# Graph network: edge-message max aggregation, relational convolution layers, and normalisation

A Trainium2 kernel in raw Bass, and a series of changes to it. Each change is traced through the code, then its result is given.

The kernel builds the tables `p_tab` and `q_tab` from the node features, then `edge_sweep` walks GROUPS groups of four 128-edge tiles, with gpsimd gathering rows, the sync engine filling rings, and the tensor, scalar and vector engines working as a software pipeline. The vector engine merges 16-column windows into `acc` by maximum and into `cnt` by addition, at bases read from `base_i`. Column statistics of `acc` are then taken, and the next block normalises `acc` with them, adds `x` and applies a layer norm in chunks of 512 nodes with two ring slots. `conv_sweep` and `node_update` repeat for each convolution layer, and a last layer norm writes `out`. Semaphore counts, in the pipelined loops derived from the step number and the slot, order producers and readers inside a block.

## The inputs

The reference program's inputs, by name, type and shape:

~~~text
x: float32 [6250, 128]
src: int32 [106250]
dst: int32 [106250]
edge_type_8: int32 [106250]
L0_gnn_W1: float32 [256, 128]
L0_gnn_b1: float32 [128]
L0_gnn_W2: float32 [128, 128]
L0_gnn_b2: float32 [128]
L0_gnn_gamma: float32 [128]
L0_gnn_beta: float32 [128]
L1_gnn_W1: float32 [8, 128, 128]
L1_gnn_root1: float32 [128, 128]
L1_gnn_b1: float32 [128]
L1_gnn_W2: float32 [8, 128, 128]
L1_gnn_root2: float32 [128, 128]
L1_gnn_b2: float32 [128]
L1_gnn_W3: float32 [8, 128, 128]
L1_gnn_root3: float32 [128, 128]
L1_gnn_b3: float32 [128]
L1_gnn_res_w: float32 [128, 128]
L1_gnn_res_b: float32 [128]
~~~

## The kernel

This version passes the check below. Parts that the changes do not touch are left out, as marked.

~~~python
from contextlib import ExitStack, nullcontext
import concourse.bass as bass
from concourse import mybir
ALU = mybir.AluOpType
ACT = mybir.ActivationFunctionType
AX = mybir.AxisListType
F32 = mybir.dt.float32
BF16 = mybir.dt.bfloat16
I32 = mybir.dt.int32
SP, DVE = mybir.EngineType.SP, mybir.EngineType.DVE
P = 128
WINDOW = 16
GROUP = 4
SLOTS = 4
CHUNK = 4 * P
BIG = 2.0 ** 100
SPLIT = 3
EPS = 1e-5
EXP_LIMIT = 30.0
def run_steps(engine, step, count, lag, unroll):
    first = 2 * unroll
    assert lag <= first
    stop = count - count % unroll
    for s in range(first):
        step(s, s % unroll)
    with engine.Fori(first // unroll, stop // unroll) as i:
        for phase in range(unroll):
            step(i * unroll + phase, phase)
    for s in range(stop, count + lag):
        step(s, s % unroll)
def active(s, lag, count):
    return not isinstance(s, int) or 0 <= s - lag < count
def later(s, n):
    return not isinstance(s, int) or s >= n
def build_gnn(nc, x, src, dst, edge_type, w1, b1, w2, b2, gamma, beta, conv_w, conv_root, conv_b, res_w, res_b, out):
    N, D = x.shape
    E = src.shape[0]
    R = conv_w[0].shape[0]
    LAYERS = len(conv_w)
    assert D == P and R * WINDOW == P
    UNIT = P * GROUP * SLOTS
    GROUPS = -(-E // UNIT) * SLOTS
    TILES = GROUPS * GROUP
    BLOCKS = -(-(TILES + GROUP * SLOTS) // P)
    COLS = BLOCKS * P
    CHUNKS = -(-N // CHUNK)
    NP = -(-N // P) * P
    LAST = NP - (CHUNKS - 1) * CHUNK
    assert NP >= N + WINDOW and LAST % P == 0 and CHUNKS % 2 == 1
    PAD_DST = 2 * N
    MAX_STEPS = (N - 1) // WINDOW
    STAT = next(n for n in range(512, 0, -1) if N % n == 0)
    SIDE = 16 * (2 + GROUP)
    def width(c):
        return (LAST if c == CHUNKS - 1 else CHUNK) if isinstance(c, int) else CHUNK
    with ExitStack() as ctx:
        sems = []
        def sb(name, shape, dt=F32):
            return ctx.enter_context(nc.sbuf_tensor(name, shape, dt))
        def sem(name):
            s = ctx.enter_context(nc.semaphore(name))
            sems.append(s)
            return s
        def dram(name, shape, dt=F32):
            return nc.dram_tensor(name, shape, dt).ap()
        p_tab = dram("p_tab", [NP * SPLIT, P], BF16)
        q_tab = dram("q_tab", [NP, P])
        h_tab = dram("h_tab", [NP, P])
        x1_tab = dram("x1_tab", [NP, P])
        rel_tab = dram("rel_tab", [COLS, P], BF16)
        reset_tab = dram("reset_tab", [COLS, P], BF16)
        cnt_tab = dram("cnt_tab", [R * NP])
        inv_tab = dram("inv_tab", [R * NP])
        acc = sb("acc", [P, NP])
        res_buf = sb("res_buf", [P, max(NP, TILES * R)])
        type_hot = res_buf[:, 0:TILES * R].rearrange("p (t r) -> p t r", r=R)
        cnt = sb("cnt", [R, NP])
        ident = sb("ident", [P, P])
        iota_p = sb("iota_p", [P, 1])
# ... lines 80 to 104 left out
        key_rn = sb("key_rn", [P, COLS])
        base_i = sb("base_i", [1, COLS], I32)
        facts = sb("facts", [P, 4])
        norm = sb("norm", [P, 2])
# ... lines 109 to 114 left out
        def carve():
            at = [0]
            def take(shape, dt=F32, parts=P):
# ... lines 118 to 127 left out
                if len(shape) > 1:
                    v = v.rearrange("p (" + " ".join(names) + ") -> p " + " ".join(names),
                                    **{names[k]: shape[k] for k in range(1, len(shape))})
                return v
            return take
        banks = [ctx.enter_context(nc.psum_tensor(f"bank{i}", [P, 512], F32)) for i in range(8)]
        chain = sem("chain")
# ... lines 135 to 139 left out
        stored2 = [sem(f"stored2_{k}") for k in range(2)]
        filled = sem("filled")
        row_landed = [sem(f"row_landed{t}") for t in range(SLOTS * GROUP)]
        side_landed = [sem(f"side_landed{g}") for g in range(SLOTS)]
# ... lines 144 to 151 left out
        def block_end():
# ... lines 153 to 157 left out
            nc.all_engine_barrier()
        def stand(engine):
            engine.sem_inc(stood, 1)
        def linker(engine, semaphore):
            count = [0]
            def link(instruction):
                count[0] += 1
                instruction.then_inc(semaphore, 1)
                engine.wait_ge(semaphore, count[0])
            return link
        take = carve()
# ... lines 169 to 173 left out
        FULL = E // P
        WHOLE = FULL // P
        TAIL = E - FULL * P
        with nc.Block() as block:
            @block.sync
            def _(sp):
                sp.wait_ge(filled, 1)
                for table, edges in ((dst_i, dst), (src_i, src), (type_i, edge_type)):
                    sp.dma_start(table[:, 0:WHOLE, :],
# ... lines 183 to 228 left out
            def _(dve):
# ... lines 230 to 232 left out
                dve.memset(type_i, 0)
                dve.drain().then_inc(filled, 1)
                dve.wait_ge(landed, 16 * 9)
                dve.wait_ge(idx_ready, 1)
# ... lines 237 to 284 left out
            def _(pe):
                pe.wait_ge(hot_ready, 1)
                for k in range(2):
                    last = nc.tensor.transpose(banks[0][0:1, k * P:(k + 1) * P], pair[:, k:k + 1], ident[:, :])
                last.then_inc(z_done, 1)
                pe.wait_ge(hot_ready, 2)
                nc.tensor.matmul(banks[0][:, 0:4], ones_row[0:1, :], facts_row[:, :], start=True, stop=True).then_inc(z_done, 1)
                for n, table in enumerate((src_f, type_f, lasts)):
                    for a in range(BLOCKS):
                        last = nc.tensor.transpose(banks[1 + 2 * n + a // GROUP][:, (a % GROUP) * P:(a % GROUP + 1) * P],
                                                   table[:, a, :], ident[:, :])
                        if a in (GROUP - 1, BLOCKS - 1):
                            last.then_inc(m_done, 1)
# ... lines 298 to 303 left out
        def window_tables(sweeps=None, by_edge=False):
            def guard(engine):
                return engine.If(sweeps > 1) if sweeps is not None else nullcontext()
            with nc.Block() as block:
                @block.sync
                def _(sp):
                    with guard(sp):
                        sp.wait_ge(scan_done, 1)
                        with nc.allow_non_contiguous_dma("rows of 256 bytes"):
                            sp.dma_start(rel_tab.rearrange("(a q) e -> q a e", q=P), rel_bf).then_inc(stored[0], 16)
                        sp.wait_ge(stored[0], 16)
                        stand(sp)
# ... lines 316 to 357 left out
                def _(pe):
                    with guard(pe):
                        pe.wait_ge(hot_ready, 1)
                        for a in range(BLOCKS):
                            nc.tensor.transpose(banks[a // GROUP][:, (a % GROUP) * P:(a % GROUP + 1) * P], rel[:, a, :],
                                                ident[:, :])
                            last = nc.tensor.transpose(banks[2 + a // GROUP][0:1, (a % GROUP) * P:(a % GROUP + 1) * P],
                                                       base_f[:, a:a + 1], ident[:, :])
                        last.then_inc(m_done, 1)
# ... lines 367 to 374 left out
        with nc.Block() as block:
            @block.sync
            def _(sp):
                def step(c, k):
                    if active(c, 0, CHUNKS):
                        n = width(c) // P
                        if later(c, 2):
                            sp.wait_ge(turned, c - 1)
                        if isinstance(c, int) and c == CHUNKS - 1:
                            sp.wait_ge(filled, 1)
                            sp.dma_start(x_ring[0:N - c * CHUNK, k, 0, :], x[c * CHUNK:N, :]).then_inc(landed2[k], 16)
                        else:
# ... lines 387 to 402 left out
            def _(pe):
                def step(c, k):
                    if active(c, 0, CHUNKS):
                        n = width(c) // P
                        pe.wait_ge(landed2[k], (c // 2 + 1) * 16 if isinstance(c, int) else (c - k) * 8 + 16)
                        if later(c, 2):
                            pe.wait_ge(turned_copied, c - 1)
# ... lines 410 to 427 left out
            def _(act):
                def step(c, k):
                    if active(c, 0, CHUNKS):
                        w = width(c)
                        act.wait_ge(turned, c + 1)
                        if later(c, 2):
                            act.wait_ge(z_done, c - 1)
                        nc.scalar.copy(xt[:, k, 0:w], banks[k][:, 0:w]).then_inc(turned_copied, 1)
                    if active(c, 1, CHUNKS):
                        d, j = c - 1, (k + 1) % 2
                        n = width(d) // P
                        act.wait_ge(z_done, d + 1)
                        if later(d, 2):
                            act.wait_ge(stored2[j], (d // 2) * 16 if isinstance(d, int) else (d - j) * 8)
                        nc.scalar.copy(q_rows[:, j, 0:n, :], banks[4 + j][:, 0:n * P].rearrange("p (t d) -> p t d", d=P)).then_inc(z_copied, 1)
                run_steps(act, step, CHUNKS, 1, 2)
            @block.gpsimd
            def _(pool):
                pool.wait_ge(turned, CHUNKS - 2)
                pool.memset(x_ring[:, (CHUNKS - 1) % 2, 0, :], 0.0).then_inc(filled, 1)
            @block.vector
            def _(dve):
                dve.memset(acc[:, :], -BIG)
                dve.memset(cnt[:, :], 0.0)
                def step(c, k):
                    n = width(c) // P
                    left, parts = p_f[:, k, 0:n, :], p_parts[:, k, 0:n, :, :]
                    dve.wait_ge(z_done, c + 1)
                    if later(c, 2):
                        dve.wait_ge(stored[k], (c // 2) * 16 if isinstance(c, int) else (c - k) * 8)
                    link_at = c * 5
                    nc.vector.tensor_tensor(left, banks[2 + k][:, 0:n * P].rearrange("p (t d) -> p t d", d=P),
                                            b1_rows[:, None, :].to_broadcast([P, n, P]), ALU.add).then_inc(chain, 1)
                    dve.wait_ge(chain, link_at + 1)
                    nc.vector.tensor_copy(parts[:, :, 0, :], left).then_inc(chain, 1)
                    dve.wait_ge(chain, link_at + 2)
                    nc.vector.tensor_tensor(left, left, parts[:, :, 0, :], ALU.subtract).then_inc(chain, 1)
                    dve.wait_ge(chain, link_at + 3)
                    nc.vector.tensor_copy(parts[:, :, 1, :], left).then_inc(chain, 1)
                    dve.wait_ge(chain, link_at + 4)
                    nc.vector.tensor_tensor(left, left, parts[:, :, 1, :], ALU.subtract).then_inc(chain, 1)
                    dve.wait_ge(chain, link_at + 5)
                    nc.vector.tensor_copy(parts[:, :, 2, :], left).then_inc(m_done, 1)
                run_steps(dve, step, CHUNKS, 0, 2)
# ... lines 472 to 485 left out
        def gather_rows(pool, table, reader_done):
            def body(i):
                for g in range(SLOTS):
                    pool.wait_ge(idx_ready, i * SLOTS + g + 1)
                    if not isinstance(i, int):
                        pool.wait_ge(reader_done, (i - 1) * SLOTS + g + 1)
                    stand(pool)
                    for t in range(g * GROUP, (g + 1) * GROUP):
                        pool.indirect_dma_start(rows[:, t, :], None, table,
                                                bass.IndirectOffsetOnAxis(ap=idx_stage[:, t:t + 1], axis=0)
                                                ).then_inc(row_landed[t], 16)
            body(0)
            with pool.Fori(1, GROUPS // SLOTS) as i:
                body(i)
        def stage_indices(act, s, k):
            stand(act)
            nc.scalar.copy(idx_stage[:, k * GROUP:(k + 1) * GROUP],
                           src_c[:, bass.ds(s * GROUP, GROUP)]).then_inc(idx_ready, 1)
        def rows_here(pe, s, k, t):
            pe.wait_ge(row_landed[k * GROUP + t], (s // SLOTS + 1) * 16 if isinstance(s, int) else (s - k) * 4 + 16)
        def tile_bases(engine, s):
            _, values = nc.values_load_multi_w_load_instructions(
                base_i[0:1, bass.ds(s * GROUP, GROUP)], engines=[engine], min_val=0, max_val=N,
                skip_runtime_bounds_check_because="the tables hold no base above N")
            return values
        def edge_sweep():
            with nc.Block() as block:
                @block.gpsimd
                def _(pool):
                    gather_rows(pool, q_tab, z_done)
                @block.sync
                def _(sp):
                    def step(s, k):
                        if later(s, SLOTS):
                            sp.wait_ge(scan_done, s - SLOTS + 1)
                        sp.dma_start(rel_ring[:, k, :], rel_flat[None, bass.ds(s * (GROUP * P), GROUP * P)]
                                     .to_broadcast([WINDOW * SPLIT, GROUP * P])).then_inc(side_landed[k], 16)
                        sp.dma_start(reset_ring[:, k, :], reset_flat[None, bass.ds(s * (GROUP * P), GROUP * P)]
                                     .to_broadcast([P, GROUP * P])).then_inc(side_landed[k], 16)
                        for t, b in enumerate(tile_bases(SP, s)):
                            sp.dma_start(p_ring[:, k * GROUP + t, :], p_tab[bass.ds(b * SPLIT, WINDOW * SPLIT), :]
                                         ).then_inc(side_landed[k], 16)
                    run_steps(sp, step, GROUPS, 0, SLOTS)
                def side_here(engine, s, k):
                    engine.wait_ge(side_landed[k], (s // SLOTS + 1) * SIDE if isinstance(s, int) else (s - k) * (SIDE // SLOTS) + SIDE)
                @block.tensor
                def _(pe):
                    def step(s, k):
                        b = k % 2
                        if active(s, 0, GROUPS):
                            side_here(pe, s, k)
                            pe.wait_ge(hot_ready, s + 1)
                            if later(s, 2):
                                pe.wait_ge(g_ready, s - 1)
                            for t in range(GROUP):
# ... lines 541 to 567 left out
                            nc.tensor.matmul(best.rearrange("p (t n) -> p t n", n=WINDOW), big_mat[:, :], select[:, c, :, 0, :], start=True, stop=False,
                                             skip_group_check=True)
                            nc.tensor.matmul(best, negbig_row[:, :], ones_row[0:1, 0:GROUP * WINDOW], start=False,
                                             stop=False, skip_group_check=True)
                            for t in range(GROUP):
                                nc.tensor.matmul(best[:, t * WINDOW:(t + 1) * WINDOW], scanned_t[:, c, t, :],
                                                 select[:, c, t, 0, :], start=False, stop=True, skip_group_check=True)
                                last = nc.tensor.matmul(
                                    banks[6 + c][0:R, (GROUP + t) * WINDOW:(GROUP + t + 1) * WINDOW],
                                    type_now[:, c, t, :], select[:, c, t, 1, :], start=False, stop=True,
                                    skip_group_check=True)
                            last.then_inc(window_done, 1)
                    run_steps(pe, step, GROUPS, 5, SLOTS)
                @block.scalar
                def _(act):
                    nc.scalar.preload_act_table_set("natural_log_exp_and_others")
                    for k in range(SLOTS):
                        stage_indices(act, k, k)
                    def step(s, k):
                        if active(s, 1, GROUPS):
                            b = (k + 1) % 2
                            act.wait_ge(clamp_ready, s)
                            if later(s, 3):
                                act.wait_ge(g_ready, s - 2)
                            now = er[:, b, :]
                            done = (s - 1) * 3
                            nc.scalar.activation(now, zc[:, b, :], ACT.Exp).then_inc(act_chain, 1)
                            act.wait_ge(act_chain, done + 1)
                            nc.scalar.activation(now, now, ACT.Square, bias=1.0).then_inc(act_chain, 1)
                            act.wait_ge(act_chain, done + 2)
                            nc.scalar.activation(now, now, ACT.Ln, bias=1.0).then_inc(act_chain, 1)
# ... lines 599 to 611 left out
                def _(dve):
                    def step(s, k):
# ... lines 614 to 635 left out
                            nc.vector.scalar_tensor_tensor(out=g_t[:, b, :], in0=er[:, b, :], scalar=-0.5, in1=banks[b][:, :],
                                                           op0=ALU.add, op1=ALU.mult).then_inc(g_ready, 1)
                        if active(s, 4, GROUPS):
                            if later(s, 6):
                                dve.wait_ge(window_done, s - 5)
                            first = (s - 4) * GROUP
                            nc.vector.tensor_copy(type_now[:, b, :, :], type_hot[:, bass.ds(first, GROUP), :])
                            nc.vector.tensor_tensor(
                                select[:, b, :, :, :],
                                iota_row[:, None, None, 0:WINDOW].to_broadcast([P, GROUP, 2, WINDOW]),
                                keys[:, bass.ds(first, GROUP), :, None].to_broadcast([P, GROUP, 2, WINDOW]),
                                ALU.is_equal).then_inc(select_ready, 1)
                        if active(s, 6, GROUPS):
                            dve.wait_ge(window_done, s - 5)
                            at = (s - 6) * (2 * GROUP)
                            for t, w in enumerate(tile_bases(DVE, s - 6)):
                                if later(s, 7) or t:
                                    dve.wait_ge(merged, at + 2 * t)
                                nc.vector.tensor_tensor(acc[:, bass.ds(w, WINDOW)], acc[:, bass.ds(w, WINDOW)],
                                                        banks[6 + b][:, t * WINDOW:(t + 1) * WINDOW], ALU.max).then_inc(merged, 1)
                                nc.vector.tensor_tensor(cnt[:, bass.ds(w, WINDOW)], cnt[:, bass.ds(w, WINDOW)],
                                                        banks[6 + b][0:R, (GROUP + t) * WINDOW:(GROUP + t + 1) * WINDOW],
                                                        ALU.add).then_inc(merged, 1)
                    run_steps(dve, step, GROUPS, 6, SLOTS)
            block_end()
        type_now = take([2, GROUP, R])
        sweeps = nc.values_load(passes_i[0:1, 0:1], min_val=1, max_val=P * (MAX_STEPS + 1),
                                skip_runtime_bounds_check_because="the kernel works it out from spans of at most N")
        with nc.Fori(0, sweeps):
            edge_sweep()
            window_tables(sweeps, True)
# ... lines 667 to 669 left out
        mv = take([8])
        spread = take([R * NP // P])
        with nc.Block() as block:
            @block.sync
            def _(sp):
                sp.dma_start(cnt_tab.rearrange("(r n) -> r n", r=R), cnt[:, :]).then_inc(landed2[0], 16)
                sp.wait_ge(landed2[0], 16)
                sp.dma_start(spread, cnt_tab.rearrange("(p n) -> p n", p=P)).then_inc(landed2[1], 16)
                sp.wait_ge(spread_ready, 1)
                sp.dma_start(inv_tab.rearrange("(p n) -> p n", p=P), spread).then_inc(landed3[0], 16)
                sp.wait_ge(landed3[0], 16)
                sp.dma_start(cnt[:, :], inv_tab.rearrange("(r n) -> r n", r=R)).then_inc(landed3[1], 16)
                sp.wait_ge(landed3[1], 16)
            @block.vector
            def _(dve):
                link = linker(dve, chain)
                dve.wait_ge(landed2[1], 16)
                link(nc.vector.tensor_scalar(spread, spread, facts[:, 3:4], 1.0, ALU.mult, ALU.max))
                nc.vector.reciprocal(spread, spread).then_inc(spread_ready, 1)
                nc.vector.memset(acc[:, N:NP], 0.0)
                def part(s, k):
                    here = acc[:, bass.ds(s * STAT, STAT)]
                    at = 2 * s
                    if later(s, 1):
                        dve.wait_ge(scaled, at + s)
                    nc.vector.tensor_scalar(nodes_ok, here, -BIG / 2, None, ALU.is_gt).then_inc(scaled, 1)
                    dve.wait_ge(scaled, at + s + 1)
                    nc.vector.scalar_tensor_tensor(out=here, in0=here, scalar=cols[:, 0:1], in1=nodes_ok, op0=ALU.add,
                                                   op1=ALU.mult).then_inc(scaled, 1)
                    dve.wait_ge(scaled, at + s + 2)
                    nc.vector.bn_stats(stats[:, bass.ds(s, 1), :], here).then_inc(scaled, 1)
                part(0, 0)
                with dve.Fori(1, N // STAT) as i:
                    part(i, 0)
                dve.wait_ge(scaled, 3 * (N // STAT))
# ... lines 705 to 712 left out
            def _(act):
                act.wait_ge(hot_ready, 1)
                nc.scalar.activation(mv[:, 3:4], mv[:, 2:3], ACT.Sqrt).then_inc(z_copied, 1)
                link = linker(act, act_chain)
                link(nc.scalar.copy(w_cur[:, :], w_all[:, 0:R * P]))
                link(nc.scalar.copy(b_cur[:, :], cols[:, 4:5]))
        block_end()
        take = carve()
        y_t = take([2, CHUNK])
        x_rows = take([2, GROUP, P])
        v_rows = take([2, GROUP, P])
        x1_rows = take([2, GROUP, P])
# ... lines 725 to 749 left out
        def half16(c, k):
            return (c // 2) * 16 if isinstance(c, int) else (c - k) * 8
        with nc.Block() as block:
            @block.sync
            def _(sp):
                def step(c, k):
                    if active(c, 0, CHUNKS):
                        if later(c, 2):
                            sp.wait_ge(filled, c - 1)
                        if isinstance(c, int) and c == CHUNKS - 1:
                            sp.wait_ge(spread_ready, 1)
                            sp.dma_start(x_rows[0:N - c * CHUNK, k, 0, :], x[c * CHUNK:N, :]).then_inc(landed2[k], 16)
                        else:
                            sp.dma_start(x_rows[:, k, :, :],
                                         x[bass.ds(c * CHUNK, CHUNK), :].rearrange("(t p) d -> p t d", p=P)).then_inc(landed2[k], 16)
                    if active(c, 2, CHUNKS):
                        d = c - 2
                        n = width(d) // P
                        sp.wait_ge(scaled, d + 1)
                        for table, done in ((h_tab, stored), (x1_tab, stored2)):
                            sp.dma_start(table[bass.ds(d * CHUNK, n * P), :].rearrange("(t p) d -> p t d", p=P),
                                         x1_rows[:, k, 0:n, :]).then_inc(done[k], 16)
                run_steps(sp, step, CHUNKS, 2, 2)
                for k in range(2):
                    sp.wait_ge(stored[k], 16 * ((CHUNKS + 1 - k) // 2))
                    sp.wait_ge(stored2[k], 16 * ((CHUNKS + 1 - k) // 2))
            @block.scalar
            def _(act):
                def step(c, k):
                    if active(c, 0, CHUNKS):
                        w = width(c)
                        if later(c, 2):
                            act.wait_ge(turned, c - 1)
                        nc.scalar.activation(y_t[:, k, 0:w], acc[:, bass.ds(c * CHUNK, w)], ACT.Identity,
                                             bias=norm[:, 1:2], scale=norm[:, 0:1]).then_inc(clamp_ready, 1)
                        act.wait_ge(hot_ready, c + 1)
                        ln_root(act, k, w // P)
                    if active(c, 1, CHUNKS):
# ... lines 788 to 794 left out
                        stand(act)
                        nc.scalar.copy(acc[:, bass.ds(d * CHUNK, w)], banks[4 + j][:, 0:w]).then_inc(z_copied, 1)
                        nc.scalar.activation(res_buf[:, bass.ds(d * CHUNK, w)], banks[6 + j][:, 0:w], ACT.Identity,
                                             bias=cols[:, 3:4]).then_inc(z_copied, 1)
                run_steps(act, step, CHUNKS, 1, 2)
            @block.tensor
            def _(pe):
                def step(c, k):
                    if active(c, 0, CHUNKS):
                        n = width(c) // P
                        pe.wait_ge(clamp_ready, c + 1)
                        if later(c, 2):
                            pe.wait_ge(filled, c - 1)
                        for t in range(n):
                            last = nc.tensor.transpose(banks[k][:, t * P:(t + 1) * P], y_t[:, k, t * P:(t + 1) * P], ident[:, :])
# ... lines 810 to 815 left out
                            pe.wait_ge(turned_copied, d - 1)
                        for t in range(w // P):
                            last = nc.tensor.transpose(banks[2 + j][:, t * P:(t + 1) * P], x1_rows[:, j, t, :], ident[:, :])
                        last.then_inc(m_done, 1)
                        pe.wait_ge(turned_copied, d + 1)
                        if later(d, 2):
                            pe.wait_ge(z_copied, 2 * d - 2)
                        nc.tensor.matmul(banks[4 + j][:, 0:w], root_all[:, 0:P], x1_t[:, j, 0:w], start=True, stop=True)
                        nc.tensor.matmul(banks[6 + j][:, 0:w], resw_sb[:, :], x1_t[:, j, 0:w], start=True, stop=True
                                         ).then_inc(window_done, 1)
                run_steps(pe, step, CHUNKS, 1, 2)
            @block.vector
            def _(dve):
                def step(c, k):
                    n = width(c) // P
                    dve.wait_ge(turned, c + 1)
                    dve.wait_ge(landed2[k], half16(c, k) + 16)
                    if later(c, 2):
                        dve.wait_ge(scaled, c - 1)
                    nc.vector.tensor_tensor(v_rows[:, k, 0:n, :], banks[k][:, 0:n * P].rearrange("p (t d) -> p t d", d=P),
                                            x_rows[:, k, 0:n, :], ALU.add).then_inc(filled, 1)
                    dve.wait_ge(filled, c + 1)
                    ln_stats_of(dve, k, n, c * 3)
                    dve.wait_ge(recip_ready, c + 1)
                    if later(c, 2):
                        dve.wait_ge(stored[k], half16(c, k))
                        dve.wait_ge(stored2[k], half16(c, k))
                        dve.wait_ge(m_done, c - 1)
                    ln_apply(dve, k, n, c * 3 + 3)
                run_steps(dve, step, CHUNKS, 0, 2)
            @block.gpsimd
            def _(pool):
                pool.wait_ge(filled, CHUNKS - 2)
                pool.memset(x_rows[:, (CHUNKS - 1) % 2, 0, :], 0.0).then_inc(spread_ready, 1)
        block_end()
        take = carve()
# ... lines 852 to 855 left out
        def conv_sweep():
            with nc.Block() as block:
                @block.gpsimd
                def _(pool):
                    gather_rows(pool, h_tab, z_done)
                @block.tensor
                def _(pe):
                    def step(s, k):
                        b, c = k % 2, (k + 1) % 2
                        if active(s, 0, GROUPS):
# ... lines 866 to 872 left out
                            last.then_inc(z_done, 1)
                            pe.wait_ge(spread_ready, s + 1)
                            if later(s, 2):
                                pe.wait_ge(scaled, s - 1)
# ... lines 877 to 890 left out
                def _(act):
                    for k in range(SLOTS):
                        stage_indices(act, k, k)
                    def step(s, k):
                        if active(s, 1, GROUPS):
                            c = (k + 1) % 2
                            act.wait_ge(z_done, s)
                            if later(s, 3):
                                act.wait_ge(scaled, s - 2)
                            nc.scalar.copy(z_sb[:, c, :], banks[c][:, :]).then_inc(z_copied, 1)
                            stage_indices(act, s + (SLOTS - 1), (k + SLOTS - 1) % SLOTS)
                    run_steps(act, step, GROUPS, 1, SLOTS)
                @block.vector
                def _(dve):
                    def step(s, k):
                        b = k % 2
                        if active(s, 0, GROUPS):
                            if later(s, 2):
                                dve.wait_ge(z_done, s - 1)
                            nc.vector.tensor_tensor(
                                onehot[:, b, :, :], iota_row[:, None, :].to_broadcast([P, GROUP, P]),
                                key_rn[:, bass.ds(s * GROUP, GROUP), None].to_broadcast([P, GROUP, P]),
                                ALU.is_equal).then_inc(hot_ready, 1)
                            if later(s, 2):
                                dve.wait_ge(spread_done, s - 1)
                            for t, w in enumerate(tile_bases(DVE, s)):
                                last = nc.vector.tensor_tensor(
                                    spread_t[:, b, t, :, :], cnt[:, None, bass.ds(w, WINDOW)].to_broadcast([R, R, WINDOW]),
                                    diag[:, :, None].to_broadcast([R, R, WINDOW]), ALU.mult)
                            last.then_inc(spread_ready, 1)
                        if active(s, 2, GROUPS):
                            dve.wait_ge(z_copied, s - 1)
                            dve.wait_ge(spread_done, s - 1)
                            if later(s, 4):
                                dve.wait_ge(window_done, s - 3)
                            nc.vector.tensor_tensor(z_mean[:, b, :, :, :].rearrange("p t r n -> p (t r n)"), z_sb[:, b, :],
                                                    banks[2 + b][:, :], ALU.mult).then_inc(scaled, 1)
                        if active(s, 4, GROUPS):
                            dve.wait_ge(window_done, s - 3)
                            for t, w in enumerate(tile_bases(DVE, s - 4)):
                                if later(s, 5) or t:
                                    dve.wait_ge(merged, (s - 4) * GROUP + t)
                                nc.vector.tensor_tensor(acc[:, bass.ds(w, WINDOW)], acc[:, bass.ds(w, WINDOW)],
                                                        banks[4 + b][:, t * WINDOW:(t + 1) * WINDOW], ALU.add).then_inc(merged, 1)
                    run_steps(dve, step, GROUPS, 4, SLOTS)
            block_end()
        take = carve()
        relu_t = take([2, CHUNK])
        h_t = take([2, CHUNK])
        h_rows = take([2, GROUP, P])
        def node_update(layer):
            with nc.Block() as block:
                @block.scalar
                def _(act):
                    nc.scalar.copy(root_cur[:, :], root_all[:, bass.ds((layer + 1) * P, P)]).then_inc(act_chain, 1)
                    def step(c, k):
                        if active(c, 0, CHUNKS):
                            w = width(c)
                            if later(c, 2):
                                act.wait_ge(g_ready, c - 1)
                            nc.scalar.activation(relu_t[:, k, 0:w], acc[:, bass.ds(c * CHUNK, w)], ACT.Relu,
                                                 bias=b_cur[:, :]).then_inc(clamp_ready, 1)
                        if active(c, 1, CHUNKS):
                            d, j = c - 1, (k + 1) % 2
                            w = width(d)
                            act.wait_ge(z_done, d + 1)
                            act.wait_ge(clamp_ready, d + 1)
                            stand(act)
                            nc.scalar.copy(acc[:, bass.ds(d * CHUNK, w)], banks[2 + j][:, 0:w]).then_inc(z_copied, 1)
                    run_steps(act, step, CHUNKS, 1, 2)
                    act.wait_ge(clamp_ready, CHUNKS)
                    nc.scalar.copy(w_cur[:, :], w_all[:, bass.ds((layer + 1) * (R * P), R * P)])
                    nc.scalar.copy(b_cur[:, :], cols[:, bass.ds(layer + 5, 1)])
                @block.vector
                def _(dve):
                    def step(c, k):
                        if active(c, 0, CHUNKS):
                            w = width(c)
                            dve.wait_ge(clamp_ready, c + 1)
                            if later(c, 2):
                                dve.wait_ge(z_done, c - 1)
                            nc.vector.tensor_tensor(h_t[:, k, 0:w], relu_t[:, k, 0:w], res_buf[:, bass.ds(c * CHUNK, w)],
                                                    ALU.add).then_inc(g_ready, 1)
                        if active(c, 1, CHUNKS):
                            d, j = c - 1, (k + 1) % 2
                            n = width(d) // P
                            dve.wait_ge(turned, d + 1)
                            if later(d, 2):
                                dve.wait_ge(stored[j], half16(d, j))
                            nc.vector.tensor_copy(h_rows[:, j, 0:n, :], banks[j][:, 0:n * P].rearrange("p (t d) -> p t d", d=P)
                                                  ).then_inc(turned_copied, 1)
                    run_steps(dve, step, CHUNKS, 1, 2)
                @block.tensor
                def _(pe):
                    pe.wait_ge(act_chain, 1)
                    def step(c, k):
                        w = width(c)
                        pe.wait_ge(g_ready, c + 1)
                        if later(c, 2):
                            pe.wait_ge(turned_copied, c - 1)
                        for t in range(w // P):
                            last = nc.tensor.transpose(banks[k][:, t * P:(t + 1) * P], h_t[:, k, t * P:(t + 1) * P], ident[:, :])
                        last.then_inc(turned, 1)
                        if later(c, 2):
                            pe.wait_ge(z_copied, c - 1)
                        nc.tensor.matmul(banks[2 + k][:, 0:w], root_cur[:, :], h_t[:, k, 0:w], start=True, stop=True
                                         ).then_inc(z_done, 1)
                    run_steps(pe, step, CHUNKS, 0, 2)
                @block.sync
                def _(sp):
                    def step(c, k):
                        n = width(c) // P
                        sp.wait_ge(turned_copied, c + 1)
                        sp.dma_start(h_tab[bass.ds(c * CHUNK, n * P), :].rearrange("(t p) d -> p t d", p=P),
                                     h_rows[:, k, 0:n, :]).then_inc(stored[k], 16)
                    run_steps(sp, step, CHUNKS, 0, 2)
                    for k in range(2):
                        sp.wait_ge(stored[k], 16 * ((CHUNKS + 1 - k) // 2))
            block_end()
        with nc.Fori(0, LAYERS) as layer:
            windows = nc.values_load(passes_i[0:1, 1:2], min_val=1, max_val=MAX_STEPS + 1,
                                     skip_runtime_bounds_check_because="the kernel works it out from spans of at most N")
            with nc.Fori(0, windows):
                conv_sweep()
                window_tables(windows, False)
            node_update(layer)
        with nc.Block() as block:
            @block.sync
            def _(sp):
                def step(c, k):
                    if active(c, 0, CHUNKS):
                        n = width(c) // P
                        if later(c, 2):
                            sp.wait_ge(filled, c - 1)
                        for table, ring, done in ((x1_tab, y_rows, landed2), (h_tab, x_rows, landed3)):
                            sp.dma_start(ring[:, k, 0:n, :], table[bass.ds(c * CHUNK, n * P), :].rearrange("(t p) d -> p t d", p=P)
                                         ).then_inc(done[k], 16)
                    if active(c, 1, CHUNKS):
                        d, j = c - 1, (k + 1) % 2
                        sp.wait_ge(scaled, d + 1)
                        if isinstance(d, int) and d == CHUNKS - 1:
                            sp.dma_start(out[d * CHUNK:N, :], x1_rows[0:N - d * CHUNK, j, 0, :]).then_inc(stored[j], 16)
                        else:
                            sp.dma_start(out[bass.ds(d * CHUNK, CHUNK), :].rearrange("(t p) d -> p t d", p=P),
                                         x1_rows[:, j, :, :]).then_inc(stored[j], 16)
                run_steps(sp, step, CHUNKS, 1, 2)
                for k in range(2):
                    sp.wait_ge(stored[k], 16 * ((CHUNKS + 1 - k) // 2))
            @block.scalar
            def _(act):
                def step(c, k):
                    act.wait_ge(hot_ready, c + 1)
                    ln_root(act, k, width(c) // P)
                run_steps(act, step, CHUNKS, 0, 2)
            @block.vector
            def _(dve):
                def step(c, k):
                    n = width(c) // P
                    dve.wait_ge(landed2[k], half16(c, k) + 16)
                    dve.wait_ge(landed3[k], half16(c, k) + 16)
                    if later(c, 2):
                        dve.wait_ge(scaled, c - 1)
                    nc.vector.tensor_tensor(v_rows[:, k, 0:n, :], y_rows[:, k, 0:n, :], x_rows[:, k, 0:n, :],
                                            ALU.add).then_inc(filled, 1)
                    dve.wait_ge(filled, c + 1)
                    ln_stats_of(dve, k, n, c * 3)
                    dve.wait_ge(recip_ready, c + 1)
                    if later(c, 2):
                        dve.wait_ge(stored[k], half16(c, k))
                    ln_apply(dve, k, n, c * 3 + 3)
                run_steps(dve, step, CHUNKS, 0, 2)
_INS = ["x", "src", "dst", "edge_type_8",
# ... lines 1063 to 1065 left out
def kernel(**inputs):
    import numpy as _np
    import concourse.bacc as _bacc
    from concourse import mybir as _mybir
    from concourse.bass_utils import run_bass_kernel_spmd as _run
    nc = _bacc.Bacc("TRN2", target_bir_lowering=False, num_devices=1)
    arrays, t = {}, {}
    for name in _INS:
        a = _np.ascontiguousarray(inputs[name])
        arrays[f"in_{name}_dram"] = a
        t[name] = nc.dram_tensor(f"in_{name}_dram", a.shape, _mybir.dt.from_np(a.dtype), kind="ExternalInput").ap()
    shape = tuple(inputs["x"].shape)
    out = nc.dram_tensor("out_0_dram", shape, _mybir.dt.float32, kind="ExternalOutput").ap()
# ... lines 1079 to 1086 left out
~~~

## The check

Each version is built for the chip and then run in the instruction-level simulator with its race detector on. The run must end, and the outputs must be finite and agree with the reference within bounds. A version can fail by a data race (a PSUM bank conflict among them), a semaphore race, a deadlock, NaN or inf, wrong values, a read of memory that it has not written, or a refusal by the build. The simulator fills memory that was never written with NaN and refuses most reads of bytes that still belong to an earlier tile.

## Change 1, to the kernel above

~~~diff
--- before.py
+++ after.py
@@ -7,7 +7,6 @@
 F32 = mybir.dt.float32
 BF16 = mybir.dt.bfloat16
 I32 = mybir.dt.int32
-SP, DVE = mybir.EngineType.SP, mybir.EngineType.DVE
 P = 128
 WINDOW = 16
 GROUP = 4
@@ -503,11 +502,8 @@
                            src_c[:, bass.ds(s * GROUP, GROUP)]).then_inc(idx_ready, 1)
         def rows_here(pe, s, k, t):
             pe.wait_ge(row_landed[k * GROUP + t], (s // SLOTS + 1) * 16 if isinstance(s, int) else (s - k) * 4 + 16)
-        def tile_bases(engine, s):
-            _, values = nc.values_load_multi_w_load_instructions(
-                base_i[0:1, bass.ds(s * GROUP, GROUP)], engines=[engine], min_val=0, max_val=N,
-                skip_runtime_bounds_check_because="the tables hold no base above N")
-            return values
+        def tile_base(engine, s, t):
+            return engine.value_load(base_i[0:1, bass.ds(s * GROUP + t, 1)], min_val=0, max_val=N)
         def edge_sweep():
             with nc.Block() as block:
                 @block.gpsimd
@@ -522,7 +518,8 @@
                                      .to_broadcast([WINDOW * SPLIT, GROUP * P])).then_inc(side_landed[k], 16)
                         sp.dma_start(reset_ring[:, k, :], reset_flat[None, bass.ds(s * (GROUP * P), GROUP * P)]
                                      .to_broadcast([P, GROUP * P])).then_inc(side_landed[k], 16)
-                        for t, b in enumerate(tile_bases(SP, s)):
+                        for t in range(GROUP):
+                            b = tile_base(sp, s, t)
                             sp.dma_start(p_ring[:, k * GROUP + t, :], p_tab[bass.ds(b * SPLIT, WINDOW * SPLIT), :]
                                          ).then_inc(side_landed[k], 16)
                     run_steps(sp, step, GROUPS, 0, SLOTS)
@@ -580,7 +577,6 @@
                     run_steps(pe, step, GROUPS, 5, SLOTS)
                 @block.scalar
                 def _(act):
-                    nc.scalar.preload_act_table_set("natural_log_exp_and_others")
                     for k in range(SLOTS):
                         stage_indices(act, k, k)
                     def step(s, k):
@@ -648,7 +644,8 @@
                         if active(s, 6, GROUPS):
                             dve.wait_ge(window_done, s - 5)
                             at = (s - 6) * (2 * GROUP)
-                            for t, w in enumerate(tile_bases(DVE, s - 6)):
+                            for t in range(GROUP):
+                                w = tile_base(dve, s - 6, t)
                                 if later(s, 7) or t:
                                     dve.wait_ge(merged, at + 2 * t)
                                 nc.vector.tensor_tensor(acc[:, bass.ds(w, WINDOW)], acc[:, bass.ds(w, WINDOW)],
@@ -913,7 +910,8 @@
                                 ALU.is_equal).then_inc(hot_ready, 1)
                             if later(s, 2):
                                 dve.wait_ge(spread_done, s - 1)
-                            for t, w in enumerate(tile_bases(DVE, s)):
+                            for t in range(GROUP):
+                                w = tile_base(dve, s, t)
                                 last = nc.vector.tensor_tensor(
                                     spread_t[:, b, t, :, :], cnt[:, None, bass.ds(w, WINDOW)].to_broadcast([R, R, WINDOW]),
                                     diag[:, :, None].to_broadcast([R, R, WINDOW]), ALU.mult)
@@ -927,7 +925,8 @@
                                                     banks[2 + b][:, :], ALU.mult).then_inc(scaled, 1)
                         if active(s, 4, GROUPS):
                             dve.wait_ge(window_done, s - 3)
-                            for t, w in enumerate(tile_bases(DVE, s - 4)):
+                            for t in range(GROUP):
+                                w = tile_base(dve, s - 4, t)
                                 if later(s, 5) or t:
                                     dve.wait_ge(merged, (s - 4) * GROUP + t)
                                 nc.vector.tensor_tensor(acc[:, bass.ds(w, WINDOW)], acc[:, bass.ds(w, WINDOW)],
~~~

The change replaces the grouped load `tile_bases` with one `tile_base` load per tile, and drops the `SP` and `DVE` constants and the `preload_act_table_set` call in `edge_sweep`. Two things are to be checked: whether each `tile_base` value comes from the `base_i` entry and on the engine that its access needs, and whether `ACT.Exp`, `ACT.Square` and `ACT.Ln` each run with a table set that holds them.

`tile_bases` read four entries, `base_i[0:1, bass.ds(s * GROUP, GROUP)]`, and gave the t-th to tile t. `tile_base` reads the single entry at `s * GROUP + t` for t from 0 to 3, with the same bounds 0 and N, so tile t gets the same base. The new call gives no `skip_runtime_bounds_check_because`; the old call's reason, that the tables hold no base above N, means that a check would pass. A base of N touches columns N to N + 15, which `NP >= N + WINDOW` covers. The handle is `sp` where the value addresses `p_tab` and `dve` where it addresses `acc` or `cnt`. The merge still adds 2 to `merged` for each tile, 8 for each step, as `at + 2 * t` expects. The four printed calls that named `SP` or `DVE` are replaced. Entry and engine agree at each access.

The removed `preload_act_table_set` carries no `then_inc` and writes no tensor. `ACT.Exp`, `ACT.Square` and `ACT.Ln` stay in place. The Trainium skill's page "ScalarE: Activation LUTs" says that the compiler back end puts a table load before every activation that needs one. Each function therefore meets a set that holds it, and a set switch costs only time.

Verdict: it passes the check.

Result: the version passed the check.

## Change 2, to the kernel above

~~~diff
--- before.py
+++ after.py
@@ -580,7 +580,6 @@
                     run_steps(pe, step, GROUPS, 5, SLOTS)
                 @block.scalar
                 def _(act):
-                    nc.scalar.preload_act_table_set("natural_log_exp_and_others")
                     for k in range(SLOTS):
                         stage_indices(act, k, k)
                     def step(s, k):
~~~

The change removes the `preload_act_table_set` call that opens the scalar engine's program in `edge_sweep`. Two things are to be checked: whether the counts that `stage_indices` and the activations give to `idx_ready` and `act_chain` are the ones their waiters expect, and whether `ACT.Exp`, `ACT.Square` and `ACT.Ln` each run with a table set that holds them.

The removed line carries no `then_inc` and no wait. The loop `for k in range(SLOTS)` still calls `stage_indices` four times, each adding 1 to `idx_ready`, and `body(0)` of `gather_rows` waits for 1, 2, 3 and 4. In a step, `done = (s - 1) * 3`; `ACT.Exp` raises `act_chain` to `done + 1`, `ACT.Square` to `done + 2` and `ACT.Ln` to `done + 3`. The waits between them ask for `done + 1` and `done + 2`, and the next step's `done` is 3 higher. Those counts are the ones the waiters ask for.

The line's work was to make one table set active early. `ACT.Exp` and `ACT.Ln` need tables, and the Trainium skill's page "ScalarE: Activation LUTs" states two things: `natural_log_exp_and_others` holds both, and a pass of the compiler back end puts a load before every activation that needs one. The three functions thus keep a set that holds them without the explicit call. Only the number and the moments of the loads, about 2.7 µs for each switch, can change, and `act_chain` orders the values whatever the time.

Verdict: it passes the check.

Result: the version passed the check.

## Change 3, on top of change 1

~~~diff
--- before.py
+++ after.py
@@ -577,6 +577,7 @@
                     run_steps(pe, step, GROUPS, 5, SLOTS)
                 @block.scalar
                 def _(act):
+                    nc.scalar.preload_act_table_set("natural_log_exp_and_others")
                     for k in range(SLOTS):
                         stage_indices(act, k, k)
                     def step(s, k):
@@ -683,7 +684,6 @@
                 dve.wait_ge(landed2[1], 16)
                 link(nc.vector.tensor_scalar(spread, spread, facts[:, 3:4], 1.0, ALU.mult, ALU.max))
                 nc.vector.reciprocal(spread, spread).then_inc(spread_ready, 1)
-                nc.vector.memset(acc[:, N:NP], 0.0)
                 def part(s, k):
                     here = acc[:, bass.ds(s * STAT, STAT)]
                     at = 2 * s
@@ -825,6 +825,9 @@
             def _(dve):
                 def step(c, k):
                     n = width(c) // P
+                    if isinstance(c, int) and c == CHUNKS - 1:
+                        dve.wait_ge(filled, c - 1)
+                        nc.vector.memset(x_rows[:, k, 0, :], 0.0).then_inc(spread_ready, 1)
                     dve.wait_ge(turned, c + 1)
                     dve.wait_ge(landed2[k], half16(c, k) + 16)
                     if later(c, 2):
~~~

The change adds `preload_act_table_set` in `edge_sweep`, removes the memset of `acc[:, N:NP]`, and adds a vector-engine memset of `x_rows[:, k, 0, :]` that increments `spread_ready`. Two things are to be checked: whether what `acc[:, N:NP]` holds stays finite and apart from the real nodes, and whether every memset of the last chunk's `x_rows` is ordered before the sync engine's load into it.

After `dve.memset(acc[:, :], -BIG)`, `part` rewrites only the first N columns. The columns from N on now keep -2^100, and a layer-norm variance over such a row squares deviations past fp32's 2^128. That is a fault, but it arises in `ln_stats_of` for the last chunk. In the vector engine's program that call stands behind the new memset and the wait for `turned`, so the memset is met first.

`CHUNKS` is odd, so `run_steps` reaches `c = CHUNKS - 1` in its trailing Python loop with k = 0. There the vector engine waits for `filled` at `c - 1`, which is CHUNKS - 2, and clears `x_rows[:, 0, 0, :]`. The gpsimd block waits for the same `filled` count, CHUNKS - 2, and clears `x_rows[:, (CHUNKS - 1) % 2, 0, :]`, the same bytes. The vector engine raises `filled` itself and has met that count in an earlier step, so its wait adds no order. The gpsimd engine waits for nothing later, and no printed wait ahead of the vector memset rests on a gpsimd increment.

The two writes are unordered. `spread_ready` also gets two increments, while the sync engine's `sp.wait_ge(spread_ready, 1)` passes on either, so the second memset can wipe freshly loaded rows of `x`.

Verdict: it fails with a data race.

Result: the version failed with a data race.

~~~text
RaceCondition: Single-core race (core 0)
WRITE(arena) without proper synchronization with prior op WRITE(arena) which is Pool instruction #853, but this WRITE is only synchronized with Pool instructions through #852.
Prior Instruction I-4737 :  PL Memset wait:S[filled]>=11 out=[dt.float32@arena_set+1024:[[9216, 128], [1, 128]]] mode=Const constant=0  update:S[spread_ready]++1
Current Instruction I-4715 : DVE Memset wait:S[filled]>=11 out=[dt.float32@arena_set+1024:[[9216, 128], [1, 128]]] mode=Const constant=0  update:S[spread_ready]++1
~~~
